# A change to a kernel

A Trainium2 kernel in raw Bass. Each change is traced through the code before it is run; then its result is given, and at the end why.

## The inputs

From the reference program:

~~~python
kernel_name = 'mk_gps_d1_gnn_r8_eb5b8d'
~~~

The reference program's inputs, by name, type and shape:

~~~text
x: float32 [6250, 256]
src: int32 [106250]
dst: int32 [106250]
L0_gnn_weight: float32 [256, 256]
L0_gnn_attn_l: float32 [4, 64]
L0_gnn_attn_r: float32 [4, 64]
L0_mix_Wqkv: float32 [256, 768]
L0_mix_Wproj: float32 [256, 256]
L0_mix_bproj: float32 [256]
L0_mix_ln_g: float32 [256]
L0_mix_ln_b: float32 [256]
L0_mix_Wg1: float32 [256, 64]
L0_mix_bg1: float32 [64]
L0_mix_Wg2: float32 [64, 256]
L0_mix_bg2: float32 [256]
L0_ffn_Wr: float32 [256, 8]
L0_ffn_br: float32 [8]
L0_ffn_ln_g: float32 [8, 256]
L0_ffn_ln_b: float32 [8, 256]
L0_ffn_W1: float32 [8, 256, 1024]
L0_ffn_b1: float32 [8, 1024]
L0_ffn_W2: float32 [8, 1024, 256]
L0_ffn_b2: float32 [8, 256]
~~~

## The kernel

This version passes the check below. Parts that the changes do not touch are left out, as marked.

~~~python
import concourse.bass as bass
from concourse import mybir
from contextlib import ExitStack
from collections import namedtuple
P = 128
N, C = 6250, 256
NT = 50
NP = NT * P
LAST = N // P
NK = C // P
HG, DG = 4, 64
DM = 32
GH = C // 4
NE, HID = 8, 1024
HJ = HID // 2
HC = HJ // P
FT = (2 * N + NE * (P - 1)) // P
ROW = C + 2 * HG
WM = C + ROW + GH
EPS = 1e-5
BIG = 3.0e38
Tile = namedtuple("Tile", "t u i")
def back(tile, lag):
    t, u = tile.t - lag, (tile.u - lag) % 2
    if isinstance(t, int) and not 0 <= t < NT:
        return None
    return Tile(t, u, tile.i + (tile.u - lag - u) // 2)
def sweep(eng, last_lag, step):
    lead = 2 * ((last_lag + 1) // 2)
    for s in range(lead):
        step(Tile(s, s % 2, s // 2))
    with eng.Fori(lead // 2, NT // 2) as i:
        for u in range(2):
            step(Tile(2 * i + u, u, i))
    for s in range(NT, NT + last_lag):
        step(Tile(s, s % 2, s // 2))
def done(tile):
    return tile.t + 3
def freed(tile):
    return tile.t + 1
def landed(tile, each=16):
    return tile.i * each + 2 * each
def left(tile, each=16):
    return tile.i * each + each
def gps_layer(nc, x, edges, wk, wqT, wv, wgnn, attn, wproj, bproj, vecs, wg1, bg1, wg2,
              wr, br, flng, flnb, w1, b1, w2, b2, out, xt_table, al_table, x4_table, xb_table):
    fp32, fp32r, i32 = mybir.dt.float32, mybir.dt.float32r, mybir.dt.int32
    ALU = mybir.AluOpType
    ACT = mybir.ActivationFunctionType
    AX = mybir.AxisListType
    ds = bass.ds
    with ExitStack() as ctx:
        def sb(name, shape, dt=fp32):
            return ctx.enter_context(nc.sbuf_tensor(name, shape, dt))
        with nc.sbuf_tensor("R1", [P, 2 * NK * NP], fp32) as R1:
            kT_all, v_all = R1[:, 0:NK * NP], R1[:, NK * NP:2 * NK * NP]
        w1_all = sb("w1_all", [P, NE * NK * HID])[:, :]
        w1_high, w1_low = sb("w1_high", [P, 2, NK * HID], fp32r), sb("w1_low", [P, 2, NK * HID], fp32r)
        xsT_high, xsT_low = sb("xsT_high", [P, 2, C], fp32r), sb("xsT_low", [P, 2, C], fp32r)
        R2 = sb("R2", [P, NE * NK * HID])
        xnT_all, hg_all = R2[:, 0:NK * NP], R2[:, NK * NP:NK * NP + NT * GH]
        w2_all = R2
        RA = sb("RA", [P, NK * WM + NK * C + 2 * C])
        wm = RA[:, 0:NK * WM].rearrange("p (k c) -> p k c", k=NK)
        wk_sb = RA[:, NK * WM:NK * (WM + C)].rearrange("p (k c) -> p k c", k=NK)
        attn_sb = RA[:, NK * (WM + C):NK * (WM + C) + 2 * C].rearrange("p (s c) -> p s c", s=2)
        b2_all = RA[:, 0:NE * C]
        R3 = sb("R3", [P, 5120])
        def pair(at, width):
            return R3[:, at:at + 2 * width].rearrange("p (u c) -> p u c", u=2)
        x_sb, xn, xnT, xt_sb = pair(0, C), pair(512, C), pair(1024, C), pair(1536, ROW)
        sg, og, x2, x4 = pair(2064, C), pair(2576, C), pair(3088, C), pair(3600, C)
        tmp, hgT, hgb, hgpre = pair(4112, DG), pair(4240, P), pair(4496, GH), pair(4624, GH)
        ek, ekT = sg, og
        ttb = R3[:, 1024:1024 + NE * P]
        rv, ohb, far = (R3[:, a:a + 4 * w].rearrange("p (b c) -> p b c", b=4) for a, w in ((0, 2 * FT), (1050, P), (1562, FT)))
        xs, xsT = R3[:, 0:C], R3[:, C:2 * C]
        hidT = R3[:, 512:512 + 2 * HID].rearrange("p (u c) -> p u c", u=2)
        y1, yw = R3[:, 3584:3584 + C], R3[:, 3840:3840 + C]
        wqT_sb = sb("wqT_sb", [P, NK, C])
        R4 = sb("R4", [P, 2 * NK * C])
        wproj_sb, m1 = (R4[:, j * NK * C:(j + 1) * NK * C].rearrange("p (k c) -> p k c", k=NK) for j in range(2))
        wg2_sb = sb("wg2_sb", [GH, C])
        bproj_sb, bg1_sb, br_sb = sb("bproj_sb", [P, C]), sb("bg1_sb", [P, GH]), sb("br_sb", [P, NE])
        vec = sb("vec", [P, 3, NK])
        wr_sb = sb("wr_sb", [P, NK, NE])
        flng_sb, flnb_sb = sb("flng_sb", [P, NK * NE]), sb("flnb_sb", [P, NK * NE])
        b1_sb = sb("b1_sb", [P, NE * 2 * HC])
        ident, ones, upper = sb("ident", [P, P]), sb("ones", [P, P]), sb("upper", [P, P])
        cols = sb("cols", [P, P])
        ctx_bd = sb("ctx_bd", [P, NK, P])
        edges_i = sb("edges_i", [P, NT * 2], i32)
        idx = sb("idx", [P, 4], i32)
        st, mv = sb("st", [P, 2, 6]), sb("mv", [P, 2, 2])
        va, rs, r2 = (sb(n, [P, 2, w]) for n, w in (("va", 3), ("rs", 3), ("r2", 1)))
# ... lines 96 to 99 left out
        TE = NT * NE
        logits = wqT_sb[:, :, :].rearrange("p k c -> p (k c)")[:, 0:TE]
        work, chosen, oh0, oh1 = (R3[:, 2048 + j * TE:2048 + (j + 1) * TE] for j in range(4))
        oh = [oh0, oh1]
        pos = R3[:, 2048 + 4 * TE:2048 + 5 * TE + NE]
        tok = R4[:, 0:16 * NT].rearrange("p (j t) -> p j t", t=NT)
        tok_i = R3[:, 4352:4352 + 6 * NT].bitcast(i32).rearrange("p (j t) -> p j t", t=NT)
        gidx, sidx, slot_w, te = (R3[:, 4652 + j * FT:4652 + (j + 1) * FT] for j in range(4))
# ... lines 108 to 110 left out
        small = sb("small", [P, 4, NE])
        small_i = sb("small_i", [P, 2, NE], i32)
        dummy = sb("dummy_row", [P, 1])
        zrow = sb("zrow", [P, C])
        bank = [ctx.enter_context(nc.psum_tensor(f"bank{b}", [P, 512], fp32)) for b in range(8)]
        at_start = {}
        def counts(prefix, names, start):
            made = [ctx.enter_context(nc.semaphore(f"{prefix}_{n}")) for n in names.split()]
            for s in made:
                at_start[id(s)] = (s, start)
            return made
        a_stats, a_mv, a_va, a_pow, a_r2, a_xn, a_tr, a_xnT, a_all, a_xb = counts(
            "a", "stats mv va pow r2 xn tr xnT all xb", 2)
        a_kmm, a_vmm, a_gmm, a_kc, a_vc, a_row, a_hg, a_gelu = counts(
            "a", "kmm vmm gmm kc vc row hg gelu", 2)
        k_exp, k_tr, k_cp, k_mm = counts("k", "exp tr cp mm", 2)
        b_omm, b_htr, b_hgT, b_gmm, b_sg, b_og, b_pmm = counts("b", "omm htr hgT gmm sg og pmm", 2)
        b_hgb, b_idx, b_al, b_lk, b_alpha, b_exp = counts("b", "hgb idx al lk alpha exp", 2)
        b_g0, b_g1, b_g2, b_gn, b_mix, b_x2, b_stats, b_mv = counts("b", "g0 g1 g2 gn mix x2 stats mv", 2)
        b_va, b_rstd, b_r2, b_x3, b_x4, b_tr, b_xnT, b_lmm, b_lc = counts(
            "b", "va rstd r2 x3 x4 tr xnT lmm lc", 2)
        t_oh, t_idx, t_mm = counts("t", "oh idx mm", 4)
        t_far, t_w = counts("t", "far0 far1 far2", 1), counts("t", "w0 w1 w2 w3", 1)
        f_gi, f_si, f_x, f_xe, f_xh, f_xl, f_h, f_ge, f_y, f_y1, f_yw = counts(
            "f", "gi si x xe xh xl hmm gelu ymm y1 yw", 1)
        f_wh, f_wl = counts("f", "wh0 wh1", 1), counts("f", "wl0 wl1", 1)
        a_in, a_xbo, b_in = counts("a", "in0 in1", 16), counts("a", "xbo0 xbo1", 16), counts("b", "in0 in1", 16)
        a_tab = counts("a", "tab0 tab1", 32)
        b_x2o, b_x4o = counts("b", "x2o0 x2o1", 16), counts("b", "x4o0 x4o1", 16)
        b_gat, (f_gat, f_add) = counts("b", "gat0 gat1", 0), counts("f", "gat add", 0)
        (s_w, s_pool, s_half, s_lnb, s_bg, s_bgc, s_prep, s_kmax, s_csum, s_ctx, s_m1, s_m1c, s_w1, s_w2, s_b2,
         s_r, s_chosen, s_tot, s_ttb, s_pos, s_diff, s_exp, s_low, s_table, s_slots, s_dummy) = counts(
            "s", "w pool half lnb bg bgc prep kmax csum ctx m1 m1c w1 w2 b2 r chosen tot ttb pos diff exp low table slots dummy", 0)
        s_held = counts("s", "held_dve held_pe held_pool", 0)
        block = ctx.enter_context(nc.Block())
        x_t, out_t, xt_t, al_t, x4_t, xb_t = (a.rearrange("(t p) c -> t p c", p=P)
                                        for a in (x, out, xt_table, al_table, x4_table, xb_table))
        def tile_of(all_tokens, k, tile):
            return all_tokens[:, ds(tile.t * P + k * NP, P)]
        @block.sync
        def _(sp):
            for t, a in ((wm[:, :, 0:C], wv), (wm[:, :, C:2 * C], wgnn), (wm[:, :, C + ROW:WM], wg1),
                         (wk_sb, wk), (attn_sb, attn), (wqT_sb, wqT), (wproj_sb, wproj), (wg2_sb, wg2),
                         (bproj_sb, bproj), (bg1_sb, bg1), (br_sb, br), (vec, vecs), (wr_sb, wr),
                         (flng_sb, flng), (flnb_sb, flnb), (b1_sb, b1), (edges_i, edges)):
                sp.dma_start(t if isinstance(t, bass.AP) else t[:], a).then_inc(s_w, 16)
            def load_a(s):
                sp.lower_val(s.t), sp.lower_val(freed(s)), sp.lower_val(landed(s))
                if e := back(s, 0):
                    sp.wait_ge(a_xn, freed(e))
                    sp.wait_ge(a_xb, freed(e))
                    sp.dma_start(x_sb[:, e.u, :], x_t[e.t, :, :]).then_inc(a_in[e.u], 16)
                if e := back(s, 1):
                    sp.lower_val(done(e)), sp.lower_val(e.t)
                    sp.wait_ge(a_xb, done(e))
                    sp.dma_start(xb_t[e.t, :, :], x2[:, e.u, :]).then_inc(a_xbo[e.u], 16)
            sweep(sp, 1, load_a)
            def rows_b(s):
                sp.lower_val(s.t), sp.lower_val(freed(s)), sp.lower_val(s.i)
                if e := back(s, 0):
                    sp.wait_ge(b_x2, freed(e))
                    sp.dma_start(x_sb[:, e.u, :], xb_t[e.t, :, :]).then_inc(b_in[e.u], 16)
                if e := back(s, 2):
                    sp.lower_val(done(e)), sp.lower_val(e.t)
                    sp.wait_ge(b_x2, done(e))
                    sp.dma_start(out_t[e.t, :, :], x2[:, e.u, :]).then_inc(b_x2o[e.u], 16)
                if e := back(s, 5):
                    sp.lower_val(done(e)), sp.lower_val(e.t)
                    sp.wait_ge(b_x4, done(e))
                    sp.dma_start(x4_t[e.t, :, :], x4[:, e.u, :]).then_inc(b_x4o[e.u], 16)
            sp.wait_ge(a_xn, NT + 2)
            for u in range(2):
                sp.wait_ge(a_xbo[u], 16 * (NT // 2 + 1))
            sweep(sp, 5, rows_b)
            sp.wait_ge(s_ctx, 1)
            sp.dma_start(w1_all, w1).then_inc(s_w1, 16)
            sp.dma_start(b2_all, b2).then_inc(s_b2, 16)
            sp.wait_ge(b_omm, NT + 2)
            sp.wait_ge(b_hgb, NT + 2)
            sp.dma_start(w2_all[:, :], w2).then_inc(s_w2, 16)
            sp.dma_start(out[NP:NP + P, :], zrow[:, :]).then_inc(s_dummy, 16)
            sp.wait_ge(s_dummy, 16)
            sp.wait_ge(f_add, 16 * FT)
            for u in range(2):
                sp.wait_ge(b_x2o[u], 16 * (NT // 2 + 1))
                sp.wait_ge(b_x4o[u], 16 * (NT // 2 + 1))
        @block.gpsimd
        def _(pool):
# ... lines 199 to 218 left out
            def power(s, va_sem, s_out, freed_by):
                pool.wait_ge(va_sem, done(s))
                pool.wait_ge(freed_by, freed(s))
                nc.gpsimd.tensor_tensor(rs[:, s.u, :], va[:, s.u, :], cexp[:, :], ALU.pow).then_inc(s_out, 1)
            def step_a(s):
                if back(s, 0):
                    pool.wait_ge(a_r2, freed(s))
                    power(s, a_va, a_pow, a_xn)
                if e := back(s, 1):
                    pool.wait_ge(a_pow, done(e))
                    pool.wait_ge(a_hg, freed(e))
                    nc.gpsimd.tensor_tensor(r2[:, e.u, :], rs[:, e.u, 1:2], rs[:, e.u, 2:3], ALU.mult).then_inc(a_r2, 1)
                if back(s, 0):
                    pool.wait_ge(a_in[s.u], landed(s))
                    pool.wait_ge(a_xbo[s.u], left(s))
                    nc.gpsimd.tensor_tensor(x2[:, s.u, :], x_sb[:, s.u, :], bproj_sb[:, :], ALU.add).then_inc(a_xb, 1)
# ... lines 235 to 239 left out
            def step_b(s):
                if e := back(s, 4):
                    power(e, b_va, b_rstd, b_r2)
                if back(s, 0):
# ... lines 244 to 247 left out
                    pool.sem_inc(s_held[2], 1)
                    nc.gpsimd.indirect_dma_start(out=xt_sb[:, u, :], out_offset=None, in_=xt_table,
                                                 in_offset=bass.IndirectOffsetOnAxis(ap=idx[:, 2 * u:2 * u + 1], axis=0)
                                                 ).then_inc(b_gat[u], 16)
                    nc.gpsimd.indirect_dma_start(out=g2[:, u, :], out_offset=None, in_=al_table,
                                                 in_offset=bass.IndirectOffsetOnAxis(ap=idx[:, 2 * u + 1:2 * u + 2], axis=0)
                                                 ).then_inc(b_gat[u], 16)
            sweep(pool, 4, step_b)
            pool.wait_ge(b_omm, NT + 2)
            pool.wait_ge(b_pmm, NT + 2)
            nc.gpsimd.iota(tok[:, 0, :], pattern=[[P, NT]], base=0, channel_multiplier=1,
                           allow_small_or_imprecise_dtypes=True).then_inc(s_pool, 1)
            pool.wait_ge(s_slots, 1)
            for u in range(2):
                pool.wait_ge(b_x2o[u], 16 * (NT // 2 + 1))
                pool.wait_ge(b_x4o[u], 16 * (NT // 2 + 1))
            pool.wait_ge(s_dummy, 16)
            def gather(t):
                pool.wait_ge(f_x, t + 1)
                nc.gpsimd.tensor_copy(idx[:, 0:1], gidx[:, ds(t, 1)]).then_inc(f_gi, 1)
                pool.wait_ge(f_gi, t + 2)
                pool.sem_inc(s_held[2], 1)
                nc.gpsimd.indirect_dma_start(out=xs, out_offset=None, in_=x4_table,
                                             in_offset=bass.IndirectOffsetOnAxis(ap=idx[:, 0:1], axis=0)
                                             ).then_inc(f_gat, 16)
            def add(t):
                if not (isinstance(t, int) and t == 0):
                    pool.wait_ge(f_add, 16 * t)
                nc.gpsimd.tensor_copy(idx[:, 1:2], sidx[:, ds(t, 1)]).then_inc(f_si, 1)
                pool.wait_ge(f_si, t + 2)
                pool.wait_ge(f_yw, t + 2)
                pool.sem_inc(s_held[2], 1)
                nc.gpsimd.indirect_dma_start(out=out, out_offset=bass.IndirectOffsetOnAxis(ap=idx[:, 1:2], axis=0),
                                             in_=yw, in_offset=None, compute_op=ALU.add).then_inc(f_add, 16)
            for t in range(3):
                gather(t)
            add(0)
            with pool.Fori(3, FT) as t:
                gather(t)
                add(t - 2)
            add(FT - 2)
            add(FT - 1)
        @block.scalar
        def _(act):
            def step_a(s):
                if back(s, 0):
                    act.wait_ge(a_tr, done(s))
                    act.wait_ge(a_gmm, freed(s))
                    nc.scalar.copy(xnT[:, s.u, :], bank[s.u][:, 0:C]).then_inc(a_xnT, 1)
                if e := back(s, 1):
                    u = e.u
                    act.wait_ge(a_kmm, done(e))
                    nc.scalar.copy(kT_all.rearrange("p (k n) -> p k n", k=NK)[:, :, ds(e.t * P, P)],
                                   bank[2 + u][:, 0:C].rearrange("p (k n) -> p k n", k=NK)).then_inc(a_kc, 1)
                    act.wait_ge(a_vmm, done(e))
                    nc.scalar.copy(v_all[:, ds(e.t * C, C)], bank[4 + u][:, 0:C]).then_inc(a_vc, 1)
                if e := back(s, 0):
                    nc.scalar.copy(xnT_all.rearrange("p (k n) -> p k n", k=NK)[:, :, ds(e.t * P, P)],
                                   bank[e.u][:, 0:C].rearrange("p (k n) -> p k n", k=NK)).then_inc(a_all, 1)
                if e := back(s, 3):
                    u = e.u
                    act.wait_ge(a_row, done(e))
                    act.dma_start(xt_t[e.t, :, :], xt_sb[:, u, :]).then_inc(a_tab[u], 16)
                    act.dma_start(al_t[e.t, :, :], xt_sb[:, u, C:C + HG]).then_inc(a_tab[u], 16)
                    act.wait_ge(a_hg, done(e))
                    nc.scalar.activation(hg_all[:, ds(e.t * GH, GH)], hgpre[:, u, :], ACT.Gelu).then_inc(a_gelu, 1)
            sweep(act, 3, step_a)
            act.wait_ge(s_kmax, 3)
            def step_k(s):
                act.wait_ge(k_tr, freed(s))
                for f in range(NK):
                    last = nc.scalar.activation(ek[:, s.u, f * P:(f + 1) * P], tile_of(kT_all, f, s), ACT.Exp,
                                                bias=nkmax[:, f:f + 1], accum_out=ksum[:, ds(s.t + f * NT, 1)])
                last.then_inc(k_exp, 1)
            sweep(act, 0, step_k)
            act.wait_ge(s_m1, 1)
            nc.scalar.copy(m1[:, :, :].rearrange("p k c -> p (k c)"), bank[4][:, 0:NK * C]).then_inc(s_m1c, 1)
            act.wait_ge(a_gelu, NT + 2)
            act.wait_ge(s_half, 2)
            def step_b(s):
                if e := back(s, 8):
                    act.wait_ge(b_lmm, done(e))
                    nc.scalar.copy(logits[:, ds(e.t * NE, NE)], bank[6 + e.u][:, C:C + NE]).then_inc(b_lc, 1)
                if e := back(s, 2):
                    act.wait_ge(b_alpha, done(e))
# ... lines 333 to 335 left out
                if e := back(s, 0):
                    act.wait_ge(b_htr, freed(e))
                    nc.scalar.copy(hgb[:, e.u, :], hg_all[:, ds(e.t * GH, GH)]).then_inc(b_hgb, 1)
                if e := back(s, 2):
                    act.wait_ge(b_exp, done(e))
                    act.wait_ge(b_x2, freed(e))
                    nc.scalar.activation(tmp[:, e.u, :], xt_sb[:, e.u, 0:DG], ACT.Copy, scale=sm[:, e.u, 0:1]).then_inc(b_g0, 1)
                if e := back(s, 2):
                    act.wait_ge(b_gmm, done(e))
                    act.wait_ge(b_og, freed(e))
                    for f in range(NK):
                        last = nc.scalar.activation(sg[:, e.u, f * P:(f + 1) * P], bank[2 + e.u][:, P * (f + 1):P * (f + 2)],
                                                    ACT.Tanh, bias=vec[:, 2, f:f + 1], scale=0.5)
                    last.then_inc(b_sg, 1)
                if e := back(s, 1):
                    act.wait_ge(b_htr, done(e))
                    act.wait_ge(b_gmm, freed(e))
                    nc.scalar.copy(hgT[0:GH, e.u, :], bank[2 + e.u][0:GH, 0:P]).then_inc(b_hgT, 1)
                if e := back(s, 6):
                    act.wait_ge(b_x3, done(e))
# ... lines 356 to 359 left out
                    act.wait_ge(b_lmm, freed(e))
                    nc.scalar.copy(xnT[:, e.u, :], bank[6 + e.u][:, 0:C]).then_inc(b_xnT, 1)
            sweep(act, 8, step_b)
            act.wait_ge(s_diff, 1)
            nc.scalar.activation(tok[:, 4, :], tok[:, 3, :], ACT.Exp).then_inc(s_exp, 1)
            act.wait_ge(s_low, 1)
            def distance(i, b):
                act.wait_ge(t_mm, 4 * i + b + 1)
                nc.scalar.activation(far[:, b, :], cols[:, 0:FT], ACT.Abs, scale=-1.0,
                                     bias=tok[:, 12 + 2 * (b % 2), ds(2 * i + b // 2, 1)]).then_inc(t_far[b], 1)
            def weight(i, b):
                act.wait_ge(t_far[b], i + 2)
                nc.scalar.activation(rv[:, b, FT:2 * FT], far[:, b, :], ACT.Relu, scale=tok[:, 9 + b % 2, ds(2 * i + b // 2, 1)],
                                     bias=tok[:, 5 + b % 2, ds(2 * i + b // 2, 1)]).then_inc(t_w[b], 1)
            with act.Fori(0, NT // 2) as i:
                distance(i, 0)
                distance(i, 1)
                weight(i, 0)
                distance(i, 2)
                weight(i, 1)
                weight(i, 2)
            act.wait_ge(s_slots, 1)
            def rows(t, u, e):
                act.wait_ge(f_x, t + 2)
                act.wait_ge(f_xl, t + 1)
                for k in range(NK):
                    last = nc.scalar.activation(xsT[:, k * P:(k + 1) * P], bank[0][:, k * P:(k + 1) * P], ACT.Identity,
                                                scale=flng_sb[:, ds(e + k * NE, 1)], bias=flnb_sb[:, ds(e + k * NE, 1)])
                last.then_inc(f_xe, 1)
                act.wait_ge(f_xe, t + 2)
                if not (isinstance(t, int) and t < 2):
                    act.wait_ge(f_h, t)
                nc.scalar.copy(xsT_high[:, u, :], xsT).then_inc(f_xh, 1)
                for k in range(NK):
                    nc.scalar.copy(w1_high[:, u, k * HID:(k + 1) * HID], w1_all[:, ds(e * (NK * HID) + k * HID, HID)]
                                   ).then_inc(f_wh[k], 1)
            def gelu(t, u, e):
                act.wait_ge(f_h, t + 2)
                if not (isinstance(t, int) and t < 2):
                    act.wait_ge(f_y, t)
                for c in range(2 * HC):
                    last = nc.scalar.activation(hidT[:, u, c * P:(c + 1) * P], bank[4 + 2 * u + c // HC][:, ds(c % HC * P, P)],
                                                ACT.Gelu, bias=b1_sb[:, ds(e * (2 * HC) + c, 1)])
                last.then_inc(f_ge, 1)
            def expert(t):
                return act.value_load(te[0:1, ds(t, 1)], min_val=0, max_val=NE - 1)
            def step_f(t, u, last=False):
                if not last:
                    rows(t + 1, 1 - u, expert(t + 1))
                gelu(t, u, expert(t))
            act.wait_ge(s_w1, 16)
            rows(0, 0, expert(0))
            step_f(0, 0)
            step_f(1, 1)
            with act.Fori(1, FT // 2) as i:
                step_f(2 * i, 0)
                step_f(2 * i + 1, 1)
            step_f(FT - 1, 0, last=True)
        @block.vector
        def _(dve):
            chained = [0]
            def link(ins):
                chained[0] += 1
                ins.then_inc(s_r, 1)
                dve.wait_ge(s_r, chained[0])
            dve.wait_ge(s_w, 17 * 16)
            dve.wait_ge(s_pool, 12)
            nc.vector.tensor_scalar(vec[:, 2, :], vec[:, 2, :], 0.5, None, ALU.mult).then_inc(s_half, 1)
            nc.vector.tensor_scalar(wproj_sb[:, :, :], wproj_sb[:, :, :], 0.5, None, ALU.mult).then_inc(s_half, 1)
            for k in range(NK):
                for s in range(2):
                    link(nc.vector.tensor_tensor(sg[:, 0, :], wm[:, k, C:2 * C], attn_sb[:, s, :], ALU.mult))
                    link(nc.vector.tensor_reduce(wm[:, k, 2 * C + s * HG:2 * C + (s + 1) * HG],
                                                 sg[:, 0, :].rearrange("p (h d) -> p h d", h=HG), AX.X, ALU.add))
            for k in range(NK):
                nc.vector.tensor_copy(R3[:, 512 + k * P:512 + (k + 1) * P],
                                      vec[:, 1, k:k + 1].to_broadcast([P, P])).then_inc(s_lnb, 1)
            dve.wait_ge(s_bg, 1)
            nc.vector.tensor_tensor(bg1_sb[:, :], bg1_sb[:, :], bank[0][:, 0:GH], ALU.add).then_inc(s_prep, 1)
            for k in range(NK):
                nc.vector.tensor_scalar(wm[:, k, C + ROW:WM], wm[:, k, C + ROW:WM], vec[:, 0, k:k + 1], None,
                                        ALU.mult).then_inc(s_prep, 1)
            dve.wait_ge(s_prep, 1 + NK)
            def variances(s, mv_sem, s_out):
                u = s.u
                dve.wait_ge(mv_sem, done(s))
                nc.vector.tensor_scalar(va[:, u, 0:2], mv[:, u, 1:2].to_broadcast([P, 2]), EPS, None, ALU.add)
                nc.vector.tensor_scalar(va[:, u, 2:3], mv[:, u, 1:2], 1.0 + EPS, EPS * EPS, ALU.mult, ALU.add
                                        ).then_inc(s_out, 1)
            def stats_a(s):
                u = s.u
                dve.wait_ge(a_in[u], landed(s))
                nc.vector.bn_stats(st[:, u, :], x_sb[:, u, :]).then_inc(a_stats, 1)
                dve.wait_ge(a_stats, done(s))
                dve.wait_ge(a_pow, freed(s))
                dve.sem_inc(s_held[0], 1)
                nc.vector.bn_aggr(mv[:, u, :], st[:, u, :]).then_inc(a_mv, 1)
                variances(s, a_mv, a_va)
            def norm_a(s):
                u = s.u
                dve.wait_ge(a_pow, done(s))
                dve.wait_ge(a_tr, freed(s))
                nc.vector.tensor_scalar(xn[:, u, :], x_sb[:, u, :], mv[:, u, 0:1], rs[:, u, 0:1],
                                        ALU.subtract, ALU.mult).then_inc(a_xn, 1)
            def take_a(s):
                u = s.u
                dve.wait_ge(a_kc, done(s))
                nc.vector.tensor_reduce(kmax[:, :, ds(s.t, 1)],
                                        kT_all.rearrange("p (k n) -> p k n", k=NK)[:, :, ds(s.t * P, P)], AX.X, ALU.max)
                dve.wait_ge(a_gmm, done(s))
                dve.wait_ge(a_tab[u], left(s, 32))
                nc.vector.tensor_copy(xt_sb[:, u, :], bank[6 + u][:, 0:ROW]).then_inc(a_row, 1)
                dve.wait_ge(a_gelu, freed(s))
                dve.wait_ge(a_r2, done(s))
                nc.vector.scalar_tensor_tensor(out=hgpre[:, u, :], in0=bank[6 + u][:, ROW:ROW + GH], scalar=r2[:, u, :],
                                               in1=bg1_sb[:, :], op0=ALU.mult, op1=ALU.add).then_inc(a_hg, 1)
            def step_a(s):
                if e := back(s, 1):
                    norm_a(e)
                if back(s, 0):
                    stats_a(s)
                if e := back(s, 3):
                    take_a(e)
# ... lines 483 to 487 left out
            nc.vector.tensor_reduce(nkmax[:, :], kmax[:, :, 0:LAST + 1], AX.X, ALU.max, negate=True).then_inc(s_kmax, 1)
            nc.vector.memset(kv[:, :, N:NP], -1e30).then_inc(s_kmax, 1)
            def step_k(s):
                dve.wait_ge(k_tr, done(s))
                dve.wait_ge(k_mm, freed(s))
                nc.vector.tensor_copy(ekT[:, s.u, :], bank[s.u][:, 0:C]).then_inc(k_cp, 1)
# ... lines 494 to 503 left out
            def mix_b(e):
                dve.wait_ge(b_pmm, done(e))
                dve.wait_ge(b_in[e.u], landed(e))
                nc.vector.tensor_tensor(x_sb[:, e.u, :], bank[4 + e.u][:, 0:C], x_sb[:, e.u, :], ALU.add).then_inc(b_mix, 1)
            def x2_b(e):
                dve.wait_ge(b_mix, done(e))
                dve.wait_ge(b_x2o[e.u], left(e))
                dve.wait_ge(b_gn, done(e))
                nc.vector.scalar_tensor_tensor(out=x2[:, e.u, :].rearrange("p (h d) -> p h d", h=HG),
                                               in0=tmp[:, e.u, :].unsqueeze(1).to_broadcast([P, HG, DG]),
                                               scalar=lg[:, e.u, 10:11],
                                               in1=x_sb[:, e.u, :].rearrange("p (h d) -> p h d", h=HG),
                                               op0=ALU.mult, op1=ALU.add).then_inc(b_x2, 1)
            def stats_b(e):
                dve.wait_ge(b_x2, done(e))
                nc.vector.bn_stats(st[:, e.u, :], x2[:, e.u, :]).then_inc(b_stats, 1)
            def aggr_b(e):
                dve.wait_ge(b_stats, done(e))
                dve.wait_ge(b_rstd, freed(e))
                dve.sem_inc(s_held[0], 1)
                nc.vector.bn_aggr(mv[:, e.u, :], st[:, e.u, :]).then_inc(b_mv, 1)
            def alpha_b(e):
                dve.wait_ge(b_gat[e.u], e.i * 32 + 32)
                dve.wait_ge(b_exp, freed(e))
                nc.vector.tensor_tensor(lg[:, e.u, 0:HG], g2[:, e.u, :], xt_sb[:, e.u, C + HG:ROW], ALU.add).then_inc(b_al, 1)
            def leaky_b(e):
                dve.wait_ge(b_al, done(e))
                nc.vector.scalar_tensor_tensor(out=lg[:, e.u, HG:2 * HG], in0=lg[:, e.u, 0:HG], scalar=0.01,
                                               in1=lg[:, e.u, 0:HG], op0=ALU.mult, op1=ALU.max).then_inc(b_lk, 1)
            def most_b(e):
                dve.wait_ge(b_lk, done(e))
                nc.vector.tensor_reduce(lg[:, e.u, 8:9], lg[:, e.u, HG:2 * HG], AX.X, ALU.max, negate=True
                                        ).then_inc(b_alpha, 1)
            def gate_b(e):
                dve.wait_ge(b_omm, done(e))
                dve.wait_ge(b_sg, done(e))
                dve.wait_ge(b_pmm, freed(e))
                nc.vector.scalar_tensor_tensor(out=og[:, e.u, :], in0=sg[:, e.u, :], scalar=1.0, in1=bank[e.u][:, 0:C],
                                               op0=ALU.add, op1=ALU.mult).then_inc(b_og, 1)
            def head_b(e, h, before, after):
                dve.wait_ge(before, done(e))
                if h == 1:
                    nc.vector.reciprocal(lg[:, e.u, 10:11], lg[:, e.u, 9:10])
                nc.vector.scalar_tensor_tensor(out=tmp[:, e.u, :], in0=xt_sb[:, e.u, h * DG:(h + 1) * DG],
                                               scalar=sm[:, e.u, h:h + 1], in1=tmp[:, e.u, :],
                                               op0=ALU.mult, op1=ALU.add).then_inc(after, 1)
            def norm_b(e):
                u = e.u
                dve.wait_ge(b_rstd, done(e))
                dve.wait_ge(b_tr, freed(e))
                dve.wait_ge(b_x4, freed(e))
                nc.vector.tensor_scalar(xn[:, u, :], x2[:, u, :], mv[:, u, 0:1], rs[:, u, 0:1],
                                        ALU.subtract, ALU.mult).then_inc(b_x3, 1)
                nc.vector.tensor_tensor(r2[:, u, :], rs[:, u, 1:2], rs[:, u, 2:3], ALU.mult).then_inc(b_r2, 1)
            def step_b(s):
                e1, e2, e3, e5 = (back(s, lag) for lag in (1, 2, 3, 5))
# ... lines 560 to 592 left out
            TOK, M, D, DIFF, EXP, W, SLOT = 0, 1, 2, 3, 4, 5, 7
# ... lines 594 to 607 left out
            link(nc.vector.tensor_tensor(te3(chosen), te3(chosen), wide(tok[:, M, :]), ALU.mult))
            nc.vector.tensor_tensor(tok[:, DIFF, :], tok[:, 10, :], tok[:, 9, :], ALU.subtract).then_inc(s_diff, 1)
            dve.sem_inc(s_chosen, 1)
            dve.wait_ge(s_exp, 1)
# ... lines 612 to 639 left out
            for k in range(2):
# ... lines 641 to 649 left out
                link(nc.vector.tensor_copy(tok[:, 12 + 2 * k, :], hi))
            link(nc.vector.tensor_scalar(tok[:, DIFF, :], tok[:, TOK, :], 1.0, None, ALU.add))
            dve.sem_inc(s_low, 1)
            def onehots(s, b, k, t):
                dve.wait_ge(t_mm, s + 1)
                nc.vector.tensor_scalar(ohb[:, b, :], cols[:, :], tok[:, 11 + 2 * k, ds(t, 1)], None,
                                        ALU.is_equal).then_inc(t_oh, 1)
                nc.vector.tensor_scalar(rv[:, b, 0:FT], cols[:, 0:FT], tok[:, 12 + 2 * k, ds(t, 1)],
                                        tok[:, DIFF, ds(t, 1)], ALU.is_equal, ALU.mult).then_inc(t_idx, 1)
                if b == 3:
                    nc.vector.tensor_scalar(rv[:, b, FT:2 * FT], cols[:, 0:FT], tok[:, 12 + 2 * k, ds(t, 1)],
                                            tok[:, W + k, ds(t, 1)], ALU.is_equal, ALU.mult).then_inc(t_w[b], 1)
            with dve.Fori(0, NT // 2) as i:
                for b in range(4):
                    onehots(4 * i + b, b, b % 2, 2 * i + b // 2)
            dve.wait_ge(s_table, 1)
            link(nc.vector.tensor_scalar(sl[:, 0, :], bank[2][:, 0:FT], 1.0, None, ALU.subtract))
            link(nc.vector.tensor_copy(slot_w, bank[2][:, FT:2 * FT]))
            link(nc.vector.tensor_scalar(gidx, sl[:, 0, :], 0.0, None, ALU.max))
            link(nc.vector.tensor_scalar(sl[:, 1, :], sl[:, 0, :], 0.0, None, ALU.is_lt))
            nc.vector.scalar_tensor_tensor(out=sidx, in0=sl[:, 1, :], scalar=dummy[:, 0:1], in1=sl[:, 0, :],
                                           op0=ALU.mult, op1=ALU.add).then_inc(s_slots, 1)
            dve.wait_ge(s_w1, 16)
            dve.wait_ge(s_b2, 16)
            def rest(t, u):
                dve.wait_ge(f_xh, t + 2)
                nc.vector.tensor_tensor(xsT_low[:, u, :], xsT, xsT_high[:, u, :], ALU.subtract).then_inc(f_xl, 1)
                e = expert(t)
                for k in range(NK):
                    dve.wait_ge(f_wh[k], t + 2)
                    nc.vector.tensor_tensor(w1_low[:, u, k * HID:(k + 1) * HID], w1_all[:, ds(e * (NK * HID) + k * HID, HID)],
                                            w1_high[:, u, k * HID:(k + 1) * HID], ALU.subtract).then_inc(f_wl[k], 1)
            def result(t, u):
                dve.wait_ge(f_y, t + 2)
                dve.wait_ge(f_yw, t + 1)
                nc.vector.tensor_tensor(y1, bank[1 + u][:, 0:C], b2_all[:, ds(expert(t) * C, C)], ALU.add).then_inc(f_y1, 1)
                dve.wait_ge(f_y1, t + 2)
                if not (isinstance(t, int) and t == 0):
                    dve.wait_ge(f_add, 16 * t)
                nc.vector.tensor_scalar(yw, y1, slot_w[:, ds(t, 1)], None, ALU.mult).then_inc(f_yw, 1)
            def expert(t):
                return dve.value_load(te[0:1, ds(t, 1)], min_val=0, max_val=NE - 1)
            rest(0, 0)
            rest(1, 1)
            rest(2, 0)
            result(0, 0)
            with dve.Fori(1, FT // 2) as i:
                rest(2 * i + 1, 1)
                result(2 * i - 1, 1)
                rest(2 * i + 2, 0)
                result(2 * i, 0)
            result(FT - 2, 1)
            result(FT - 1, 0)
        @block.tensor
        def _(pe):
            pe.wait_ge(s_lnb, NK)
            for k in range(NK):
                mm = nc.tensor.matmul(bank[0][:, 0:GH], R3[:, 512 + k * P:512 + (k + 1) * P], wm[:, k, C + ROW:WM],
                                      start=(k == 0), stop=(k == NK - 1))
            mm.then_inc(s_bg, 1)
            pe.wait_ge(s_prep, 1 + NK)
            def turn(out, src, s_out):
                for k in range(NK):
                    mm = nc.tensor.transpose(out[:, k * P:(k + 1) * P], src[:, k * P:(k + 1) * P], ident[:, :])
                mm.then_inc(s_out, 1)
            def project_a(s):
# ... lines 716 to 718 left out
                for f in range(NK):
                    for k in range(NK):
                        mm = nc.tensor.matmul(bank[2 + u][:, f * P:(f + 1) * P], wk_sb[:, k, f * P:(f + 1) * P],
                                              xnT[:, u, k * P:(k + 1) * P], start=(k == 0), stop=(k == NK - 1))
                mm.then_inc(a_kmm, 1)
# ... lines 724 to 733 left out
            def step_a(s):
                if e := back(s, 0):
                    pe.wait_ge(a_xn, done(e))
                    pe.wait_ge(a_all, freed(e))
                    turn(bank[e.u], xn[:, e.u, :], a_tr)
                if e := back(s, 1):
                    project_a(e)
            sweep(pe, 1, step_a)
            def zeros(outs, **flags):
                for o in outs:
                    mm = nc.tensor.matmul(o, zrow[:, 0:P], zrow[:, 0:o.shape[1]], **flags)
                return mm
            def step_k(s):
                if e := back(s, 0):
                    pe.wait_ge(k_exp, done(e))
                    pe.wait_ge(k_cp, freed(e))
                    turn(bank[e.u], ek[:, e.u, :], k_tr)
                if e := back(s, 1):
                    pe.wait_ge(k_cp, done(e))
                    for f in range(NK):
                        mm = nc.tensor.matmul(bank[2 + f][:, 0:P], ekT[:, e.u, f * P:(f + 1) * P],
                                              v_all[:, ds(e.t * C + f * P, P)], start=False, stop=False)
                    mm.then_inc(k_mm, 1)
# ... lines 757 to 759 left out
            sweep(pe, 1, step_k)
            zeros(sums, start=False, stop=True).then_inc(s_csum, 1)
            pe.wait_ge(s_ctx, 1)
            for k in range(NK):
# ... lines 764 to 769 left out
            def step_b(s):
# ... lines 771 to 788 left out
                if e := back(s, 0):
                    pe.wait_ge(b_hgb, done(e))
                    pe.wait_ge(b_sg, freed(e))
                    pe.sem_inc(s_held[1], 1)
                    nc.tensor.transpose(bank[2 + e.u][0:GH, 0:P], hgb[:, e.u, :], ident[:, :]).then_inc(b_htr, 1)
                if e := back(s, 7):
                    pe.wait_ge(b_xnT, done(e))
# ... lines 796 to 808 left out
            for e in range(NE):
                mm = nc.tensor.matmul(bank[0][0:NT, e:e + 1], ch3[:, :, e], ones[:, 0:1], start=True, stop=True)
            mm.then_inc(s_tot, 1)
            pe.wait_ge(s_ttb, 1)
            for e in range(NE):
                at = e * (NT + 1)
                nc.tensor.matmul(bank[1][:, at:at + NT + 1], ttb[0:NT, e * P:(e + 1) * P], upper[0:NT, 0:NT + 1],
                                 start=True, stop=False)
                mm = nc.tensor.matmul(bank[1][:, at:at + NT], upper[:, :], ch3[:, :, e], start=False, stop=True)
            mm.then_inc(s_pos, 1)
            table = bank[2][:, 0:2 * FT]
            zeros([table], start=True, stop=False)
            with pe.Fori(0, NT // 2) as i:
                for b in range(4):
                    s = 4 * i + b
                    pe.wait_ge(t_oh, s + 5)
                    pe.wait_ge(t_idx, s + 5)
                    pe.wait_ge(t_w[b], i + 2)
                    nc.tensor.matmul(table, ohb[:, b, :], rv[:, b, :], start=False, stop=False).then_inc(t_mm, 1)
            zeros([table], start=False, stop=True).then_inc(s_table, 1)
            def rows(t):
                pe.wait_ge(f_gat, 16 * t + 16)
                pe.wait_ge(f_xe, t + 1)
                turn(bank[0], xs, f_x)
            def hidden(t, u):
                pe.wait_ge(f_xl, t + 2)
                for k in range(NK):
                    pe.wait_ge(f_wl[k], t + 2)
                if not (isinstance(t, int) and t < 2):
                    pe.wait_ge(f_ge, t)
                for c in range(2 * HC):
                    out = bank[4 + 2 * u + c // HC][:, c % HC * P:(c % HC + 1) * P]
                    for k in range(NK):
                        x_high, x_low = (a[:, u, k * P:(k + 1) * P] for a in (xsT_high, xsT_low))
                        w_high, w_low = (a[:, u, k * HID + c * P:k * HID + (c + 1) * P] for a in (w1_high, w1_low))
                        nc.tensor.matmul(out, w_high, x_high, start=(k == 0), stop=False)
                        nc.tensor.matmul(out, w_high, x_low, start=False, stop=False)
                        mm = nc.tensor.matmul(out, w_low, x_high, start=False, stop=(k == NK - 1))
                mm.then_inc(f_h, 1)
            def second(t, u):
                e = pe.value_load(te[0:1, ds(t, 1)], min_val=0, max_val=NE - 1)
                pe.wait_ge(f_ge, t + 2)
                if not (isinstance(t, int) and t < 2):
                    pe.wait_ge(f_y1, t)
                for c in range(2 * HC):
                    mm = nc.tensor.matmul(bank[1 + u][:, 0:C], hidT[:, u, c * P:(c + 1) * P],
                                          w2_all[:, ds(e * (2 * HC * C) + c * C, C)], start=(c == 0), stop=(c == 2 * HC - 1))
                mm.then_inc(f_y, 1)
            pe.wait_ge(s_w2, 16)
            pe.wait_ge(s_slots, 1)
            rows(0)
            rows(1)
            hidden(0, 0)
            rows(2)
            hidden(1, 1)
            second(0, 0)
            with pe.Fori(1, FT // 2) as i:
                rows(2 * i + 1)
                hidden(2 * i, 0)
                second(2 * i - 1, 1)
                rows(2 * i + 2)
                hidden(2 * i + 1, 1)
                second(2 * i, 0)
# ... lines 872 to 874 left out
def kernel(x, src, dst, L0_gnn_weight, L0_gnn_attn_l, L0_gnn_attn_r, L0_mix_Wqkv, L0_mix_Wproj, L0_mix_bproj,
# ... lines 876 to 880 left out
    def chunks(w):
        w = np.asarray(w)
        return w.reshape(-1, P, w.shape[-1]).transpose(1, 0, 2)
    def rows(v):
        v = np.asarray(v).reshape(1, -1)
        return np.broadcast_to(v, (P, v.shape[1]))
    def columns(v):
        v = np.asarray(v)
        v = v.reshape(-1, NK, P).transpose(2, 1, 0)
        return v.reshape(P, -1)
    def tokens(a):
        padded = np.zeros(NP, np.asarray(a).dtype)
        padded[:N] = np.asarray(a)[:N]
        return padded.reshape(NT, P).T
# ... lines 895 to 912 left out
    args = {k: nc.dram_tensor(k + "_in", a.shape, mybir.dt.from_np(a.dtype), kind="ExternalInput").ap()
            for k, a in arrays.items()}
    fp32 = mybir.dt.float32
    args["out"] = nc.dram_tensor("rows_out", (NP + P, C), fp32, kind="ExternalOutput").ap()
    for name, shape in (("xt_table", (NP, ROW)), ("al_table", (NP, HG)), ("x4_table", (NP, C)),
                        ("xb_table", (NP, C))):
        args[name] = nc.dram_tensor(name, shape, fp32, kind="Internal").ap()
# ... lines 920 to 923 left out
~~~

## The check

Each version is built for the chip and then run in the instruction-level simulator with its race detector on. The run must end, and the outputs must be finite and agree with the reference within bounds. A version can fail by a data race, a semaphore race, a deadlock, NaN or inf, wrong values, a read of memory that it has not written, or a refusal by the build. The simulator fills memory that was never written with NaN and refuses most reads of bytes that still belong to an earlier tile.

## Change 1, to the kernel above

~~~diff
--- before.py
+++ after.py
@@ -44,7 +44,7 @@
     return tile.i * each + each
 def gps_layer(nc, x, edges, wk, wqT, wv, wgnn, attn, wproj, bproj, vecs, wg1, bg1, wg2,
               wr, br, flng, flnb, w1, b1, w2, b2, out, xt_table, al_table, x4_table, xb_table):
-    fp32, fp32r, i32 = mybir.dt.float32, mybir.dt.float32r, mybir.dt.int32
+    fp32, i32 = mybir.dt.float32, mybir.dt.int32
     ALU = mybir.AluOpType
     ACT = mybir.ActivationFunctionType
     AX = mybir.AxisListType
@@ -52,11 +52,10 @@
     with ExitStack() as ctx:
         def sb(name, shape, dt=fp32):
             return ctx.enter_context(nc.sbuf_tensor(name, shape, dt))
-        with nc.sbuf_tensor("R1", [P, 2 * NK * NP], fp32) as R1:
-            kT_all, v_all = R1[:, 0:NK * NP], R1[:, NK * NP:2 * NK * NP]
-        w1_all = sb("w1_all", [P, NE * NK * HID])[:, :]
-        w1_high, w1_low = sb("w1_high", [P, 2, NK * HID], fp32r), sb("w1_low", [P, 2, NK * HID], fp32r)
-        xsT_high, xsT_low = sb("xsT_high", [P, 2, C], fp32r), sb("xsT_low", [P, 2, C], fp32r)
+        R1 = sb("R1", [P, 2 * NK * NP])
+        kT_all, v_all = R1[:, 0:NK * NP], R1[:, NK * NP:2 * NK * NP]
+        w1_all = R1[:, 0:NE * NK * HID]
+        w1_tile = R1[:, NE * NK * HID:(NE + 2) * NK * HID].rearrange("p (u c) -> p u c", u=2)
         R2 = sb("R2", [P, NE * NK * HID])
         xnT_all, hg_all = R2[:, 0:NK * NP], R2[:, NK * NP:NK * NP + NT * GH]
         w2_all = R2
@@ -74,9 +73,9 @@
         ek, ekT = sg, og
         ttb = R3[:, 1024:1024 + NE * P]
         rv, ohb, far = (R3[:, a:a + 4 * w].rearrange("p (b c) -> p b c", b=4) for a, w in ((0, 2 * FT), (1050, P), (1562, FT)))
-        xs, xsT = R3[:, 0:C], R3[:, C:2 * C]
+        xs = R3[:, 0:C]
         hidT = R3[:, 512:512 + 2 * HID].rearrange("p (u c) -> p u c", u=2)
-        y1, yw = R3[:, 3584:3584 + C], R3[:, 3840:3840 + C]
+        xsT, yw, y1 = pair(2560, C), pair(3072, C), R3[:, 3584:3584 + C]
         wqT_sb = sb("wqT_sb", [P, NK, C])
         R4 = sb("R4", [P, 2 * NK * C])
         wproj_sb, m1 = (R4[:, j * NK * C:(j + 1) * NK * C].rearrange("p (k c) -> p k c", k=NK) for j in range(2))
@@ -131,9 +130,8 @@
             "b", "va rstd r2 x3 x4 tr xnT lmm lc", 2)
         t_oh, t_idx, t_mm = counts("t", "oh idx mm", 4)
         t_far, t_w = counts("t", "far0 far1 far2", 1), counts("t", "w0 w1 w2 w3", 1)
-        f_gi, f_si, f_x, f_xe, f_xh, f_xl, f_h, f_ge, f_y, f_y1, f_yw = counts(
-            "f", "gi si x xe xh xl hmm gelu ymm y1 yw", 1)
-        f_wh, f_wl = counts("f", "wh0 wh1", 1), counts("f", "wl0 wl1", 1)
+        f_gi, f_si, f_x, f_xe, f_h, f_ge, f_y, f_y1, f_yw = counts("f", "gi si x xe hmm gelu ymm y1 yw", 1)
+        f_w1 = counts("f", "w1a w1b", 1)
         a_in, a_xbo, b_in = counts("a", "in0 in1", 16), counts("a", "xbo0 xbo1", 16), counts("b", "in0 in1", 16)
         a_tab = counts("a", "tab0 tab1", 32)
         b_x2o, b_x4o = counts("b", "x2o0 x2o1", 16), counts("b", "x4o0 x4o1", 16)
@@ -270,7 +268,7 @@
                 nc.gpsimd.indirect_dma_start(out=xs, out_offset=None, in_=x4_table,
                                              in_offset=bass.IndirectOffsetOnAxis(ap=idx[:, 0:1], axis=0)
                                              ).then_inc(f_gat, 16)
-            def add(t):
+            def add(t, u):
                 if not (isinstance(t, int) and t == 0):
                     pool.wait_ge(f_add, 16 * t)
                 nc.gpsimd.tensor_copy(idx[:, 1:2], sidx[:, ds(t, 1)]).then_inc(f_si, 1)
@@ -278,15 +276,16 @@
                 pool.wait_ge(f_yw, t + 2)
                 pool.sem_inc(s_held[2], 1)
                 nc.gpsimd.indirect_dma_start(out=out, out_offset=bass.IndirectOffsetOnAxis(ap=idx[:, 1:2], axis=0),
-                                             in_=yw, in_offset=None, compute_op=ALU.add).then_inc(f_add, 16)
+                                             in_=yw[:, u, :], in_offset=None, compute_op=ALU.add).then_inc(f_add, 16)
             for t in range(3):
                 gather(t)
-            add(0)
-            with pool.Fori(3, FT) as t:
-                gather(t)
-                add(t - 2)
-            add(FT - 2)
-            add(FT - 1)
+            with pool.Fori(1, FT // 2) as i:
+                gather(2 * i + 1)
+                add(2 * i - 2, 0)
+                gather(2 * i + 2)
+                add(2 * i - 1, 1)
+            for t in range(FT - 3, FT):
+                add(t, t % 2)
         @block.scalar
         def _(act):
             def step_a(s):
@@ -379,20 +378,16 @@
                 weight(i, 1)
                 weight(i, 2)
             act.wait_ge(s_slots, 1)
+            def w1_chunk(t, u, e):
+                if not (isinstance(t, int) and t < 2):
+                    act.wait_ge(f_h, t)
+                nc.scalar.copy(w1_tile[:, u, 0:HID], w1_all[:, ds(e * (NK * HID), HID)]).then_inc(f_w1[0], 1)
             def rows(t, u, e):
                 act.wait_ge(f_x, t + 2)
-                act.wait_ge(f_xl, t + 1)
                 for k in range(NK):
-                    last = nc.scalar.activation(xsT[:, k * P:(k + 1) * P], bank[0][:, k * P:(k + 1) * P], ACT.Identity,
+                    last = nc.scalar.activation(xsT[:, u, k * P:(k + 1) * P], bank[0][:, k * P:(k + 1) * P], ACT.Identity,
                                                 scale=flng_sb[:, ds(e + k * NE, 1)], bias=flnb_sb[:, ds(e + k * NE, 1)])
                 last.then_inc(f_xe, 1)
-                act.wait_ge(f_xe, t + 2)
-                if not (isinstance(t, int) and t < 2):
-                    act.wait_ge(f_h, t)
-                nc.scalar.copy(xsT_high[:, u, :], xsT).then_inc(f_xh, 1)
-                for k in range(NK):
-                    nc.scalar.copy(w1_high[:, u, k * HID:(k + 1) * HID], w1_all[:, ds(e * (NK * HID) + k * HID, HID)]
-                                   ).then_inc(f_wh[k], 1)
             def gelu(t, u, e):
                 act.wait_ge(f_h, t + 2)
                 if not (isinstance(t, int) and t < 2):
@@ -405,9 +400,12 @@
                 return act.value_load(te[0:1, ds(t, 1)], min_val=0, max_val=NE - 1)
             def step_f(t, u, last=False):
                 if not last:
-                    rows(t + 1, 1 - u, expert(t + 1))
+                    e = expert(t + 1)
+                    w1_chunk(t + 1, 1 - u, e)
+                    rows(t + 1, 1 - u, e)
                 gelu(t, u, expert(t))
             act.wait_ge(s_w1, 16)
+            w1_chunk(0, 0, expert(0))
             rows(0, 0, expert(0))
             step_f(0, 0)
             step_f(1, 1)
@@ -671,32 +669,29 @@
                                            op0=ALU.mult, op1=ALU.add).then_inc(s_slots, 1)
             dve.wait_ge(s_w1, 16)
             dve.wait_ge(s_b2, 16)
-            def rest(t, u):
-                dve.wait_ge(f_xh, t + 2)
-                nc.vector.tensor_tensor(xsT_low[:, u, :], xsT, xsT_high[:, u, :], ALU.subtract).then_inc(f_xl, 1)
-                e = expert(t)
-                for k in range(NK):
-                    dve.wait_ge(f_wh[k], t + 2)
-                    nc.vector.tensor_tensor(w1_low[:, u, k * HID:(k + 1) * HID], w1_all[:, ds(e * (NK * HID) + k * HID, HID)],
-                                            w1_high[:, u, k * HID:(k + 1) * HID], ALU.subtract).then_inc(f_wl[k], 1)
+            def w1_chunk(t, u):
+                if not (isinstance(t, int) and t < 2):
+                    dve.wait_ge(f_h, t)
+                nc.vector.tensor_copy(w1_tile[:, u, HID:2 * HID], w1_all[:, ds(expert(t) * (NK * HID) + HID, HID)]
+                                      ).then_inc(f_w1[1], 1)
             def result(t, u):
                 dve.wait_ge(f_y, t + 2)
                 dve.wait_ge(f_yw, t + 1)
                 nc.vector.tensor_tensor(y1, bank[1 + u][:, 0:C], b2_all[:, ds(expert(t) * C, C)], ALU.add).then_inc(f_y1, 1)
                 dve.wait_ge(f_y1, t + 2)
-                if not (isinstance(t, int) and t == 0):
-                    dve.wait_ge(f_add, 16 * t)
-                nc.vector.tensor_scalar(yw, y1, slot_w[:, ds(t, 1)], None, ALU.mult).then_inc(f_yw, 1)
+                if not (isinstance(t, int) and t < 2):
+                    dve.wait_ge(f_add, 16 * t - 16)
+                nc.vector.tensor_scalar(yw[:, u, :], y1, slot_w[:, ds(t, 1)], None, ALU.mult).then_inc(f_yw, 1)
             def expert(t):
                 return dve.value_load(te[0:1, ds(t, 1)], min_val=0, max_val=NE - 1)
-            rest(0, 0)
-            rest(1, 1)
-            rest(2, 0)
+            w1_chunk(0, 0)
+            w1_chunk(1, 1)
+            w1_chunk(2, 0)
             result(0, 0)
             with dve.Fori(1, FT // 2) as i:
-                rest(2 * i + 1, 1)
+                w1_chunk(2 * i + 1, 1)
                 result(2 * i - 1, 1)
-                rest(2 * i + 2, 0)
+                w1_chunk(2 * i + 2, 0)
                 result(2 * i, 0)
             result(FT - 2, 1)
             result(FT - 1, 0)
@@ -831,19 +826,16 @@
                 pe.wait_ge(f_xe, t + 1)
                 turn(bank[0], xs, f_x)
             def hidden(t, u):
-                pe.wait_ge(f_xl, t + 2)
+                pe.wait_ge(f_xe, t + 2)
                 for k in range(NK):
-                    pe.wait_ge(f_wl[k], t + 2)
+                    pe.wait_ge(f_w1[k], t + 2)
                 if not (isinstance(t, int) and t < 2):
                     pe.wait_ge(f_ge, t)
                 for c in range(2 * HC):
-                    out = bank[4 + 2 * u + c // HC][:, c % HC * P:(c % HC + 1) * P]
                     for k in range(NK):
-                        x_high, x_low = (a[:, u, k * P:(k + 1) * P] for a in (xsT_high, xsT_low))
-                        w_high, w_low = (a[:, u, k * HID + c * P:k * HID + (c + 1) * P] for a in (w1_high, w1_low))
-                        nc.tensor.matmul(out, w_high, x_high, start=(k == 0), stop=False)
-                        nc.tensor.matmul(out, w_high, x_low, start=False, stop=False)
-                        mm = nc.tensor.matmul(out, w_low, x_high, start=False, stop=(k == NK - 1))
+                        mm = nc.tensor.matmul(bank[4 + 2 * u + c // HC][:, c % HC * P:(c % HC + 1) * P],
+                                              w1_tile[:, u, k * HID + c * P:k * HID + (c + 1) * P],
+                                              xsT[:, u, k * P:(k + 1) * P], start=(k == 0), stop=(k == NK - 1))
                 mm.then_inc(f_h, 1)
             def second(t, u):
                 e = pe.value_load(te[0:1, ds(t, 1)], min_val=0, max_val=NE - 1)
~~~

### Trace

1. Hunks in order.
 - `fp32r` is removed.
 - `R1` becomes a permanent tensor. `w1_all` is `R1[:, 0:16384]` and `w1_tile` is `R1[:, 16384:20480]`, two halves of 2048. The separate `w1_all`, `w1_high`, `w1_low`, `xsT_high` and `xsT_low` go.
 - In `R3`: `xsT` is two slots at 2560..3072, `yw` two slots at 3072..3584, and `y1` stays at 3584..3840.
 - Semaphores `f_xh`, `f_xl`, `f_wh`, `f_wl` go; `f_w1[0..1]` arrive, starting at 1.
 - Pool: `add(t, u)` reads `yw[:, u, :]`, and the gather/add loop is re-rolled by two.
 - Scalar: `w1_chunk` copies half 0, and `rows` writes `xsT[:, u]`.
 - Vector: `w1_chunk` copies half 1, and the `yw` write waits for one add fewer.
 - Tensor: `hidden` uses one fp32 matmul per k, with waits on `f_xe` and `f_w1`; banks are unchanged.

2. Sizes. FT = (12500 + 1016) // 128 = 105, so FT // 2 = 52. R1 is 25600 words, 102400 bytes. The removed tensors were 65536 + 16384 + 16384 + 2048·2 = 102400 bytes, previously allocated after R1's scope closed. Permanent space is therefore unchanged to the byte. `w1_tile` ends at 20480, inside R1.

3. Does the R1 overlay collide with kT or v? `w1_all` covers kT and part of v; `w1_tile` sits inside v (12800..25600). The load has `sp.wait_ge(s_ctx, 1)` in front. The line that increments `s_ctx` is left out; it likely comes after `s_csum`, which ends the k sweep. Both writers of `w1_tile` wait `s_w1` at 16, which follows `s_ctx`. Act's and DVE's copies write `w1_tile` only and read `w1_all`, which is disjoint from it and stable by then.

4. Does the new R3 layout overlap something live? hidT is 512..2560, xsT 2560..3072, yw 3072..3584, y1 3584..3840, and gidx/sidx/slot_w/te are 4652..5072. None meet.
 Older tenants of 2560..3584 are og (2576..3088), x2 (3088..3600), chosen (2448..2848), oh0 (2848..3248) and oh1 (3248..3648). Act's first xsT write waits `s_slots` and then `f_x` at 2. `f_x` comes from a PE transpose issued after PE's reads of `ch3`, and matmuls complete in program order, as the Trainium skill's TensorE page states. DVE's chosen and oh work is ahead of the `s_slots` instruction, which act waits for.
 x2's outgoing DMAs are waited by pool (`b_x2o[u]` at 16·26) before `gather(0)`, and every xsT and yw write is downstream of a gather. The place of `sl` is in left-out lines, but it is last read before `s_slots`.

5. Is xsT[u] protected now that the `f_xl` wait has gone? Slot u at t was read by `hidden(t-2)`. `f_h` starts at 1, so its end gives f_h = t. In `step_f` the call `w1_chunk(t + 1, 1 - u, e)` precedes `rows(t + 1, ...)` on act and holds `act.wait_ge(f_h, t)` for its own t. For t = 2 it waits f_h at 2, which is `hidden(0)` done; t = 104 waits 104, which is `hidden(102)`. For t = 0 and 1 the slots are new. Reading side: `pe.wait_ge(f_xe, t + 2)` with start 1 is met after rows(t). Bank 0 is still guarded by `pe.wait_ge(f_xe, t + 1)` in PE's `rows`.

6. Is each half of `w1_tile` guarded? Act writes columns 0..1024 and DVE 1024..2048, each after f_h ≥ t. Each increments its own semaphore, and PE waits f_w1[0] and f_w1[1] at t+2. For t = 0, both at 2 means one copy each. The matmul slice `k * HID + c * P` takes k = 0 from act's half and k = 1 from DVE's. Both writers use `ds(e * (NK * HID) ...)` for the same expert, with offset HID for half 1. Apart from its initial value, each semaphore has one incrementing engine.

7. Pool loop. gather(0), (1), (2) run first; i = 1 does gather(3), add(0), gather(4), add(1); i = 51 does gather(103), add(100), gather(104), add(101). The tail adds 102, 103, 104 with u = 0, 1, 0. Every t occurs once, and parity matches `result(2i-1, 1)` and `result(2i, 0)`. At i = 1, add(2i-2) waits f_add at 0, trivially met. Adds stay serial: add(t) waits 16t before it rewrites idx[:,1:2] and issues. Thus a full count cannot be made of two adds' partial counts.

8. yw and y1. result(t) writes yw[u] after f_add ≥ 16t − 16, meaning adds 0..t−2 landed; add(t−2) is the last reader of that slot. result(1) in the loop waits 0; result(2) waits 16, which is add(0); result(104) waits 1648, which is add(102). The pool reads after f_yw ≥ t+2. y1 is single, but `dve.wait_ge(f_yw, t + 1)` holds result(t) until the previous yw computation has read it.

9. Can the new order form a cycle?
 - PE: rows0, rows1, hidden0, rows2, hidden1, second0, then rows3, hidden2, second1, rows4, hidden3, second2.
 - Act: w0, rows0, w1, rows1, gelu0, w2, rows2, gelu1, w3, rows3, gelu2.
 - DVE: w0, w1, w2, result0, w3, result1, w4, result2.
 hidden0 needs rows0 and both chunk copies 0. rows2 needs gather(2) and f_xe 3 from act rows1. gelu0 needs hidden0; act w2 and DVE w2 need f_h 2. second0 follows gelu0 and result0 follows second0. gather(3) needs only rows2. gather(4) needs rows3 and, through queue order, add(0), which needs result0, fed by the earlier second0. rows4 comes after second1 in PE's queue.
 Mid-loop, gather(g) sits behind add(g−4), which needs second(g−4), issued before rows(g). DVE's w(t) sits behind result(t−3), which needs second(t−3), issued before hidden(t). result(t) needs add(t−2), which sits behind gather(t+1) or earlier, needing rows(t) at most; that was issued before second(t). Every edge points backwards.
 At the end DVE reaches w(104) and results 103 and 104. PE's tail (lines 872 to 874) is left out, and `hidden` and `second` keep their signatures.

10. PSUM and operand legality. `hidden` opens a start group per column chunk and finishes both k before the next chunk in the same bank, so the bank-wide clear of written bits by a first matmul loses no open partial sum. Banks 4+2u and 5+2u are rewritten after `f_ge` ≥ t, which is gelu(t−2). Output per chunk is 128 columns. Both operands are plain fp32 SBUF, the same kind as in `second`. Replacing three split products with one fp32 product does not lower precision on the page's evidence, since the split existed to approximate it. The two tensor_copy forms are SBUF to SBUF fp32 of equal shape [128, 1024].

11. Stale names. No printed line still uses `f_xh`, `f_xl`, `f_wh`, `f_wl`, `w1_high` or `xsT_low`. The initial value of `f_w1` goes through `counts`, which records every semaphore in `at_start`; the code applying it is in lines left out.

12. Weighing. No fault was found on the printed lines. The riskiest new access is act's write of `xsT[:, u]`, whose own guard was removed; it is closed by `act.wait_ge(f_h, t)` in `w1_chunk`, called just before `rows`. Second is the double-buffered yw, closed by `dve.wait_ge(f_add, 16 * t - 16)`. The remaining doubt lies in the left-out R3 users. The forecast is that the version passes.

Verdict before the run: it passes the check (chance of passing: 90 in 100).

### Result

The version passed the check.

## Why change 1 passed

A near version read memory that it had not written, or went out of bounds:

~~~text
RuntimeError: Attempt to read data for sbuf tensor R2 (id: 9) accessed memory that's potentially conflicting with
  - R1 (line 55, 
~~~

From that version to this one:

~~~diff
--- before.py
+++ after.py
@@ -53,8 +53,8 @@
         def sb(name, shape, dt=fp32):
             return ctx.enter_context(nc.sbuf_tensor(name, shape, dt))
-        with nc.sbuf_tensor("R1", [P, 2 * NK * NP], fp32) as R1:
-            kT_all, v_all = R1[:, 0:NK * NP], R1[:, NK * NP:2 * NK * NP]
-        w1_all = sb("w1_all", [P, NE * NK * HID])[:, :]
-        w1_tile = sb("w1_tile", [P, 2, NK * HID])
+        R1 = sb("R1", [P, 2 * NK * NP])
+        kT_all, v_all = R1[:, 0:NK * NP], R1[:, NK * NP:2 * NK * NP]
+        w1_all = R1[:, 0:NE * NK * HID]
+        w1_tile = R1[:, NE * NK * HID:(NE + 2) * NK * HID].rearrange("p (u c) -> p u c", u=2)
         R2 = sb("R2", [P, NE * NK * HID])
         xnT_all, hg_all = R2[:, 0:NK * NP], R2[:, NK * NP:NK * NP + NT * GH]
~~~

The risk lies in R1's lifetime. `kT_all` and `v_all` are used through the k sweep, while `xnT_all` and `hg_all` in `R2` are live from pass A. Now `R1 = sb("R1", [P, 2 * NK * NP])` keeps all 25600 words per partition for the whole kernel. `w1_all` (0..16384) and `w1_tile` (16384..20480) are views inside it.

The near version closes R1 in its `with` and then allocates 16384 + 4096 = 20480 words. `R2` therefore likely starts 5120 words before R1's old end, over the tail of `v_all`. The message names `R2` and, as far as it is printed, `R1`. The rule, as the check states it, is that the simulator refuses most reads of bytes that still belong to an earlier tile.

The kernel before the change also closed R1 early. Its five later tensors came to 16384 + 4096 + 4096 + 512 + 512 = 25600 words, enough to push `R2` just past R1. Removing the split tensors took that padding away.

Reusing R1's bytes for weights is ordered in time. The load follows `sp.wait_ge(s_ctx, 1)`, and both copy engines wait `s_w1` at 16. The line that raises `s_ctx` is left out.

On a chip. No chip run of this version is shown, and a pass in the simulator leaves that open.

The trace in hindsight. The forecast was right. Steps 2 and 3 decided it: the 102400 bytes recount correctly, and the load into R1 waits for `s_ctx`. Step 2 noted that the removed tensors came after R1's scope closed, but never said that their size had kept `R2` off R1, the point the near run exposes.

Step 4 is incomplete where it says "Older tenants of 2560..3584 are og": `sg` is `pair(2064, C)`, 2064..2576, so its last 16 columns lie under `xsT`. Its printed readers and writers belong to earlier phases. Step 10 calls both chunk copies tensor_copy forms, but act's is `nc.scalar.copy`; nothing hangs on that.

Step 3 rested on the left-out raise of `s_ctx`, step 4 on the unseen `sl`, steps 9 and 11 on the unseen PE tail and initialiser. The pass settles those for the simulator only.

To carry over. When a change removes or shrinks tensors allocated after an early-closed buffer, add up what now follows that buffer: if later allocations no longer cover its size, a tensor live at the same time can land on its bytes.
